# A change to a kernel

A Trainium2 kernel in raw Bass. Each change is traced through the code before it is run; then its result is given, and at the end why.

## The reference

~~~python
import numpy as np
import jax
import jax.numpy as jnp
def _softmax(x, axis=-1):
    return jax.nn.softmax(x, axis=axis)
def _gelu(x):
    return jax.nn.gelu(x, approximate=True)
def _silu(x):
    return jax.nn.silu(x)
def _sigmoid(x):
    return jax.nn.sigmoid(x)
def _layernorm(x, axis=-1, eps=1e-05):
    m = jnp.mean(x, axis=axis, keepdims=True)
    v = jnp.var(x, axis=axis, keepdims=True)
    return (x - m) / jnp.sqrt(v + eps)
def _scatter_add(tgt, idx, src, axis=0):
    return tgt.at[idx].add(src)
def _segment_sum(src, seg, n):
    return jax.ops.segment_sum(src, seg, n)
kernel_name = 'mk_lm_tower_d1_tok_ids256_r4_24edc1'
def setup_inputs(seed: int=0):
    np.random.seed(seed)
    _w = jnp.asarray
    def _rec_inputs():
        import jax
        import jax.numpy as jnp
        _rk = jax.random.key(seed)
        x = jax.random.randint(jax.random.fold_in(_rk, 1), (64, 128), 0, 256, jnp.int32)
        fside_BS_t = jax.random.uniform(jax.random.fold_in(_rk, 21), (64, 128), jnp.float32, 0.0, 0.999994)
        return (x, fside_BS_t)
    x, fside_BS_t = _rec_inputs()
    def _L0_tok_setup():
        import jax, jax.numpy as jnp
        import numpy as np
        NUM_ACTIONS = 256
        EMBED_DIM = 64
        B, T = (64, 1024)
        key = jax.random.key(seed)
        k_a, k_t, k_w = jax.random.split(key, 3)
        actions = jax.random.randint(k_a, (B, T), 0, NUM_ACTIONS, dtype=jnp.int64 if jax.config.jax_enable_x64 else jnp.int32)
        t = jax.random.uniform(k_t, (B, T), dtype=jnp.float32)
        weight = jax.random.normal(k_w, (EMBED_DIM, NUM_ACTIONS), dtype=jnp.float32) * (1.0 / np.sqrt(NUM_ACTIONS))
        return {'actions': actions, 't': t, 'weight': weight}
    _L0_tok_all = _L0_tok_setup()
    _L0_tok_in = {k: v for k, v in _L0_tok_all.items() if k in ('weight',)}
    del _L0_tok_all
    def _L0_attn_setup():
        import jax, jax.numpy as jnp
        import numpy as np
        B, S, F, H = (4, 256, 64, 8)
        SCALE = float(F) ** 0.5
        key = jax.random.key(seed)
        ks = jax.random.split(key, 5)
        return {'q_input': jax.random.normal(ks[0], (B, S, F), dtype=jnp.float32), 'Wq': jax.random.normal(ks[1], (F, F * H), dtype=jnp.float32) * 0.02, 'Wk': jax.random.normal(ks[2], (F, F * H), dtype=jnp.float32) * 0.02, 'Wv': jax.random.normal(ks[3], (F, F * H), dtype=jnp.float32) * 0.02, 'Wo': jax.random.normal(ks[4], (F * H, F), dtype=jnp.float32) * 0.02}
    _L0_attn_all = _L0_attn_setup()
    _L0_attn_in = {k: v for k, v in _L0_attn_all.items() if k in ('Wq', 'Wk', 'Wv', 'Wo')}
    del _L0_attn_all
    def _L0_ffn_setup():
        import jax, jax.numpy as jnp
        import numpy as np
        E, D, H, TOP_K = (6, 64, 64, 2)
        ROUTER_H = D // 2
        key = jax.random.key(seed)
        ks = jax.random.split(key, 12)
        s = 1.0 / np.sqrt(D)
        sh = 1.0 / np.sqrt(H)
        sr = 1.0 / np.sqrt(ROUTER_H)
        return {'features': jax.random.normal(ks[0], (8, 1024, D), dtype=jnp.float32), 'router_w1': jax.random.uniform(ks[1], (D, ROUTER_H), jnp.float32, -s, s), 'router_b1': jnp.zeros((ROUTER_H,), jnp.float32), 'router_w2': jax.random.uniform(ks[2], (ROUTER_H, E), jnp.float32, -sr, sr), 'router_b2': jnp.zeros((E,), jnp.float32), 'expert_w1': jax.random.uniform(ks[3], (E, D, H), jnp.float32, -s, s), 'expert_b1': jnp.zeros((E, H), jnp.float32), 'expert_w2': jax.random.uniform(ks[4], (E, H, H), jnp.float32, -sh, sh), 'expert_b2': jnp.zeros((E, H), jnp.float32), 'expert_w3': jax.random.uniform(ks[5], (E, H, D), jnp.float32, -sh, sh), 'expert_b3': jnp.zeros((E, D), jnp.float32)}
    _L0_ffn_all = _L0_ffn_setup()
    _L0_ffn_in = {k: v for k, v in _L0_ffn_all.items() if k in ('router_w1', 'router_b1', 'router_w2', 'router_b2', 'expert_w1', 'expert_b1', 'expert_w2', 'expert_b2', 'expert_w3', 'expert_b3')}
    del _L0_ffn_all
    return {'x': x, 'fside_BS_t': fside_BS_t, 'L0_tok_weight': _L0_tok_in['weight'], 'L0_attn_Wq': _L0_attn_in['Wq'], 'L0_attn_Wk': _L0_attn_in['Wk'], 'L0_attn_Wv': _L0_attn_in['Wv'], 'L0_attn_Wo': _L0_attn_in['Wo'], 'L0_ffn_router_w1': _L0_ffn_in['router_w1'], 'L0_ffn_router_b1': _L0_ffn_in['router_b1'], 'L0_ffn_router_w2': _L0_ffn_in['router_w2'], 'L0_ffn_router_b2': _L0_ffn_in['router_b2'], 'L0_ffn_expert_w1': _L0_ffn_in['expert_w1'], 'L0_ffn_expert_b1': _L0_ffn_in['expert_b1'], 'L0_ffn_expert_w2': _L0_ffn_in['expert_w2'], 'L0_ffn_expert_b2': _L0_ffn_in['expert_b2'], 'L0_ffn_expert_w3': _L0_ffn_in['expert_w3'], 'L0_ffn_expert_b3': _L0_ffn_in['expert_b3']}
def reference(x, fside_BS_t, L0_tok_weight, L0_attn_Wq, L0_attn_Wk, L0_attn_Wv, L0_attn_Wo, L0_ffn_router_w1, L0_ffn_router_b1, L0_ffn_router_w2, L0_ffn_router_b2, L0_ffn_expert_w1, L0_ffn_expert_b1, L0_ffn_expert_w2, L0_ffn_expert_b2, L0_ffn_expert_w3, L0_ffn_expert_b3):
    import jax
    import jax.numpy as jnp
    def _L0_tok_ref(actions, t, weight):
        import jax, jax.numpy as jnp
        import numpy as np
        NUM_ACTIONS = 256
        EMBED_DIM = 64
        B, T = (64, 1024)
        return jnp.take(weight.T, actions, axis=0)
    def _L0_attn_ref(q_input, Wq, Wk, Wv, Wo):
        import jax, jax.numpy as jnp
        import numpy as np
        B, S, F, H = (4, 256, 64, 8)
        SCALE = float(F) ** 0.5
        b, s, f = q_input.shape
        h = Wq.shape[1] // f
        q = (q_input.reshape(b * s, f) @ Wq).reshape(b, s, f, h)
        k = (q_input.reshape(b * s, f) @ Wk).reshape(b, s, f, h)
        v = (q_input.reshape(b * s, f) @ Wv).reshape(b, s, f, h)
        qkt = jnp.einsum('bifh,bjfh->bijh', q, k)
        attn = jax.nn.sigmoid(qkt * SCALE)
        wv = jnp.einsum('bijh,bjfh->bifh', attn, v)
        wv = wv.reshape(b * s, f * h)
        out = jax.nn.relu(wv @ Wo)
        return out.reshape(b, s, f)
    def _L0_ffn_ref(features, router_w1, router_b1, router_w2, router_b2, expert_w1, expert_b1, expert_w2, expert_b2, expert_w3, expert_b3):
        import jax, jax.numpy as jnp
        import numpy as np
        E, D, H, TOP_K = (6, 64, 64, 2)
        ROUTER_H = D // 2
        rh = jax.nn.relu(features @ router_w1 + router_b1)
        expert_logits = jax.nn.softmax(rh @ router_w2 + router_b2, axis=-1)
        top_w, top_i = jax.lax.top_k(expert_logits, TOP_K)
        routing_weights = jax.nn.softmax(top_w, axis=-1)
        h1 = jax.nn.relu(jnp.einsum('bsd,edh->bseh', features, expert_w1) + expert_b1)
        h2 = jax.nn.relu(jnp.einsum('bseh,ehf->bsef', h1, expert_w2) + expert_b2)
        expert_out = jnp.einsum('bsef,efo->bseo', h2, expert_w3) + expert_b3
        sel = jnp.take_along_axis(expert_out, top_i[:, :, :, None], axis=2)
        combined = jnp.sum(sel * routing_weights[..., None], axis=2)
        return combined
    h = _L0_tok_ref(x, fside_BS_t, L0_tok_weight)
    h = h + _L0_attn_ref(_layernorm(h, axis=-1), L0_attn_Wq, L0_attn_Wk, L0_attn_Wv, L0_attn_Wo)
    h = h + _L0_ffn_ref(_layernorm(h, axis=-1), L0_ffn_router_w1, L0_ffn_router_b1, L0_ffn_router_w2, L0_ffn_router_b2, L0_ffn_expert_w1, L0_ffn_expert_b1, L0_ffn_expert_w2, L0_ffn_expert_b2, L0_ffn_expert_w3, L0_ffn_expert_b3)
    return h
_drawn_inputs = setup_inputs
def setup_inputs(seed=0):
    import zlib
    import numpy as np
    out = dict(_drawn_inputs(seed))
    spreads = {'L0_ffn_router_b1': (0.0, 0.1),
     'L0_ffn_router_b2': (0.0, 0.1),
     'L0_ffn_expert_b1': (0.0, 0.307),
     'L0_ffn_expert_b2': (0.0, 0.1),
     'L0_ffn_expert_b3': (0.0, 0.1)}
    factors = {}
    for name, (base, spread) in spreads.items():
        noise = np.random.default_rng([zlib.crc32(name.encode()), seed]).standard_normal(out[name].shape)
        drawn = base * np.exp(spread * noise) if base else spread * noise
        out[name] = jnp.asarray(drawn.astype(out[name].dtype))
    for name, factor in factors.items():
        out[name] = (out[name] * factor).astype(out[name].dtype)
    return out
~~~

## The kernel

This version passes the check below. Parts that the changes do not touch are left out, as marked.

~~~python
from contextlib import ExitStack
import concourse.bass as bass
from concourse import mybir
F32 = mybir.dt.float32
F32R = mybir.dt.float32r
BF16 = mybir.dt.bfloat16
I32 = mybir.dt.int32
ALU = mybir.AluOpType
ACT = mybir.ActivationFunctionType
AX = mybir.AxisListType
P = 128
D = 64
HEADS = 8
NV = 256
VK = NV // P
NB = 64
S = 128
E = 6
PAIRS = E // 2
EPS = 1e-5
SCALE = float(D) ** 0.5
CG = 8
# ... lines 23 to 30 left out
NC = 16
# ... lines 32 to 39 left out
TB = 8
STEPS = NB // TB
TOK = TB * S
# ... lines 43 to 58 stand in the diff
        def sem(name):
            return ctx.enter_context(nc.semaphore(name))
        def sb(name, shape, dt=F32, where=ctx):
            return where.enter_context(nc.sbuf_tensor(name, shape, dt))
        PS = ctx.enter_context(nc.psum_tensor("PS", [P, 8, 512], F32))
        cst = sb("cst", [P, C_END])
        ident = cst[:, C_ID:C_ID + P]
# ... lines 66 to 70 left out
        rb2_s = sb("rb2_s", [P, E])
        R1 = sb("R1", [P, D // 2])
        R2 = sb("R2", [P, 4 * E])
        W1s = sb("W1s", [P, E * D])
# ... lines 75 to 81 stand in the diff
        A = sb("A", [P, NG // 2, NV], F32, att)
        VOr = sb("VOr", [P, NG // 2, D], F32, att)
# ... lines 84 to 94 stand in the diff
        Gs = [sb(f"Gs{i}", [P, QT, 2 * NV], F32, att) for i in range(GS_RING)]
        O1 = [sb(f"O1{i}", [P, 512], F32, att) for i in range(2)]
        rem = sb("rem", [P, VK, NB, FB], F32, att)
        G2 = [sb(f"G2{i}", [P, FB, NV], F32, att) for i in range(2)]
# ... lines 99 to 122 left out
        st = sb("st", [P, 4, TB])
        X2 = [sb(f"X2{i}", [P, HT]) for i in range(RING)]
        RH = sb("RH", [P, TOK // 4])
        lg = sb("lg", [P, TB, E])
        lead, beats = sb("lead", [P, TB, E, E]), sb("beats", [P, TB, E, E])
        rank = sb("rank", [P, TB, E])
        ex, second, g1, both = (sb(n, [P, TB, E]) for n in ("ex", "second", "g1", "both"))
        gate = sb("gate", [P, D])
# ... lines 131 to 138 stand in the diff
        Y = [sb(f"Y{i}", [P, TB, D]) for i in range(2)]
        ld_tab, ld_c, ld_x, ld_k, ld_q, ld_v, ld_o = (sem(n) for n in (
            "ld_tab", "ld_c", "ld_x", "ld_k", "ld_q", "ld_v", "ld_o"))
        ld_r, ld_w1, ld_b, ld_w2, ld_w3 = (sem(n) for n in ("ld_r", "ld_w1", "ld_b", "ld_w2", "ld_w3"))
        ln0, ln0_pool, const_ready, nT_ps, nT_sb, x_bits = (sem(n) for n in (
            "ln0", "ln0_pool", "const_ready", "nT_ps", "nT_sb", "x_bits"))
        ld_ids, ids_ok, ids_st = sem("ld_ids"), sem("ids_ok"), sem("ids_st")
        k_ps, k_act, k_dve, t_ps, t_act, t_dve = (sem(n) for n in ("k_ps", "k_act", "k_dve", "t_ps", "t_act", "t_dve"))
        wvo_ps, wvo_sb, vo_ps, vo_sb = (sem(n) for n in ("wvo_ps", "wvo_sb", "vo_ps", "vo_sb"))
        vo_st, vo_ld = [sem(f"vo_st{k}") for k in range(VK)], [sem(f"vo_ld{k}") for k in range(VK)]
        oh_ready, cnt_ps, cnt_sb, cnt_ld = sem("oh_ready"), sem("cnt_ps"), sem("cnt_sb"), sem("cnt_ld")
        lg_ps, a_ready = sem("lg_ps"), sem("a_ready")
        bias_ps, sel_dve, bias_dve = sem("bias_ps"), sem("sel_dve"), sem("bias_dve")
        bd_ready, g_ps, gs_act, gs_dve = (sem(n) for n in ("bd_ready", "g_ps", "gs_act", "gs_dve"))
        sent = [[sem(f"sent{i}{j}") for j in range(4)] for i in range(GS_RING)]
        o_ps, o_sb, ot_ps, h_tab = (sem(n) for n in ("o_ps", "o_sb", "ot_ps", "h_tab"))
        x_ld = [sem(f"x_ld{i}") for i in range(2)]
        oh_b, h_ps, h_sb = sem("oh_b"), sem("h_ps"), sem("h_sb")
        rem_ok, mid_ok, lo_ok, cut_dve, cut_pool = (sem(n) for n in ("rem_ok", "mid_ok", "lo_ok", "cut_dve", "cut_pool"))
        ln_dve, ln_act, ln_pool = sem("ln_dve"), sem("ln_act"), sem("ln_pool")
        x_ps, x_sb, rh_ps, rh_sb = (sem(n) for n in ("x_ps", "x_sb", "rh_ps", "rh_sb"))
        rl_ps, rt_dve, ex_act, gate_ready, gt_ps, gt_sb = (sem(n) for n in (
# ... lines 161 to 170 stand in the diff
        B_G, B_LG, B_O, B_OT = 0, 4, 4, 6
        B_H, B_X, B_L1, B_L2, B_Y = 0, 1, 3, 5, 7
        C_RL = TOK // 4
        def x_load(eng, i):
            eng.dma_start(xb[i % 2][:], ids_dram[:, i * TOK:(i + 1) * TOK].broadcast_to([P, TOK]))\
# ... lines 176 to 211 left out
        def over(ap, n):
            return ap.unsqueeze(2).broadcast_to([ap.shape[0], ap.shape[1], n])
# ... lines 214 to 218 left out
        def _(sp):
            sp.dma_start(table[:], tab.rearrange("(k p) d -> p k d", p=P)).then_inc(ld_tab, 16)
            sp.dma_start(cst[:], consts).then_inc(ld_c, 16)
# ... lines 222 to 227 left out
            sp.dma_start(rb2_s[:], rb2.broadcast_to([P, E])).then_inc(ld_r, 16)
            sp.dma_start(W1s[:], w1).then_inc(ld_w1, 16)
            for k in range(VK):
# ... lines 231 to 233 left out
                for u in range(2):
                    src = vo_dram[k * P:(k + 1) * P].rearrange("(g u c) h f -> u (c h) g f", u=2, c=CG)[u]
                    sp.dma_start(VOr[u * D:(u + 1) * D, k * UG:(k + 1) * UG, :], src).then_inc(vo_ld[k], 16)
            sp.wait_ge(ids_ok, 1)
            sp.dma_start(ids_dram.rearrange("o (b s) -> (o b) s", s=S), ids_b[:]).then_inc(ids_st, 16)
            sp.wait_ge(cnt_sb, 2)
            for u in range(2):
                sp.dma_start(cnt[:, :, u * BH:(u + 1) * BH],
                             cnt_l[32 * u:32 * u + NC].rearrange("a (n k) b -> a n k b", k=VK)).then_inc(cnt_ld, 16)
# ... lines 243 to 251 left out
            for i in range(STEPS + LAG):
                if i < STEPS:
                    if i + 4 < STEPS:
                        sp.wait_ge(oh_b, VK * (i + 3))
                        x_load(sp, i + 4)
                    sp.wait_ge(gt_sb, i + 1)
                    if i >= RING:
# ... lines 259 to 284 stand in the diff
                    sp.dma_start(out[s * TB:(s + 1) * TB].rearrange("t p f -> p t f"),
                                 Y[s % 2][:]).then_inc(y_st[s % 2], 16)
            for i in range(2):
                sp.wait_ge(y_st[i], 16 * (STEPS // 2))
        @block.gpsimd
        def _(pool):
# ... lines 291 to 295 left out
            pool.tensor_scalar(lnt[:, 2, :], lnt[:, 1, :], 1.0 / D, EPS, ALU.mult, ALU.add).then_inc(ln0_pool, 1)
# ... lines 297 to 303 left out
            def cut(i):
                pool.tensor_tensor(rem_s[1][:], last_of(Htab[:], i), last_of(upper(Htab[:]), i), ALU.subtract)\
                    .then_inc(cut_pool, 1)
                pool.wait_ge(cut_pool, 3 * i - 2)
                pool.tensor_copy(last_of(Hmid[:], i), rem_s[1][:]).then_inc(cut_pool, 1)
                pool.wait_ge(cut_pool, 3 * i - 1)
                pool.tensor_tensor(last_of(Hlo[:], i), rem_s[1][:], last_of(Hmid[:], i), ALU.subtract)\
                    .then_inc(cut_pool, 1)
# ... lines 312 to 349 stand in the diff
            act.dma_start(xt_i[:], x_t).then_inc(ld_x, 16)
            act.dma_start(ids_i[:], x_flat.rearrange("o (b s) -> (o b) s", s=S)).then_inc(ld_ids, 16)
            act.dma_start(wvt_s[:], wvt.rearrange("(q p) d -> p q d", p=P)).then_inc(ld_v, 16)
            act.dma_start(wo_s[:], wo.rearrange("p (h o) -> p h o", o=D)).then_inc(ld_o, 16)
            act.dma_start(b1_s[:], b1).then_inc(ld_b, 16)
            act.dma_start(b2_s[:], b2).then_inc(ld_b, 16)
            act.dma_start(b3_s[:], b3).then_inc(ld_b, 16)
            act.dma_start(W3s[:], w3.rearrange("(q p) o -> p q o", p=P)).then_inc(ld_w3, 16)
# ... lines 358 to 360 left out
            for odd in range(2):
                act.activation(WVO[:, odd::2, :], PS[:, 5 + 2 * odd, 0:4 * D].rearrange("p (h o) -> p h o", o=D),
                               ACT.Copy).then_inc(wvo_sb, 1)
            act.wait_ge(nT_ps, 1)
            act.activation(nT[:], PS[:, 6, 0:NV], ACT.Copy).then_inc(nT_sb, 1)
            def vo_out(k):
                act.wait_ge(vo_ps, k + 1)
                act.activation(VOs[:, k, :], PS[:, 6 + k, :], ACT.Copy).then_inc(vo_sb, 1)
            vo_out(0)
            act.wait_ge(k_ps, 2)
            act.activation(kT[:, 1::2, :], PS[:, 1, :].rearrange("p (q c) -> p q c", c=NV), ACT.Copy).then_inc(k_act, 1)
# ... lines 372 to 386 left out
            def middle(p, k):
                b0, b1 = PARTS[p][1:]
                act.wait_ge(rem_ok, VK * p + k + 1)
                act.activation(part_of_table(Hmid[:], p, k), rem[:, k, b0:b1], ACT.Copy).then_inc(mid_ok, 1)
            scores(0)
            scores(1)
            for n in range(UNITS):
                for j in (0, 1):
# ... lines 395 to 397 left out
                    act.activation(Gs[n % GS_RING][:, j, :], PS[:, B_G + j, :], ACT.Copy).then_inc(gs_act, 1)
# ... lines 399 to 416 left out
            def relu1(s, q):
                act.wait_ge(l1_ps, PAIRS * s + q + 1)
                if s >= 1:
                    act.wait_ge(l2_ps, PAIRS * (s - 1) + q + 1)
                for u in range(2):
                    ins = act.activation(H1[q][:, u * HT:(u + 1) * HT], PS[:, B_L1 + u, :], ACT.Relu,
                                         bias=b1_s[:, u, q:q + 1])
                ins.then_inc(h1_sb, 1)
            def take_h(i):
                act.wait_ge(h_ps, i + 1)
                if i >= H_RING:
# ... lines 428 to 438 stand in the diff
            def rows_out(i):
                act.wait_ge(x_ps, i + 1)
                if i >= RING:
                    act.wait_ge(l1_ps, PAIRS * (i - RING + 1))
                act.activation(X2[i % RING][:], PS[:, B_X, :], ACT.Copy).then_inc(x_sb, 1)
            def hidden_out(i):
# ... lines 445 to 447 left out
                act.activation(RH[:].rearrange("p (u k) -> p u k", u=2), PS[:, B_X:B_X + 2, 0:S], ACT.Relu, bias=rb1_s[:, 0:1]).then_inc(rh_sb, 1)
            def gates_out(i):
# ... lines 450 to 455 stand in the diff
            middle(3, 0)
            take_h(0)
# ... lines 458 to 461 left out
            act.activation(rt[:, 5, :], mhalf[:], ACT.Exp)
# ... lines 463 to 466 left out
            for i in range(STEPS + LAG):
# ... lines 468 to 475 left out
                if i + 2 < STEPS:
# ... lines 477 to 479 left out
                if a:
                    act.wait_ge(rt_dve, RT * i + 11)
                    act.activation(rt[:, 5, :], rt[:, 4, :], ACT.Exp).then_inc(ex_act, 1)
                if s > 0:
# ... lines 484 to 491 stand in the diff
                    rows_out(i + 1)
                if i == 0:
                    gates_out(0)
                    for u in range(2):
                        act.wait_ge(over_ps, u + 1)
                        act.activation(WB[0][:, 0, u * HT:(u + 1) * HT], PS[:, (B_Y, B_H)[u], :], ACT.Copy)\
# ... lines 498 to 501 left out
                if b:
                    act.wait_ge(l3_ps, s + 1)
                    act.activation(OT[:], PS[:, B_Y, :], ACT.Copy).then_inc(ot_sb, 1)
# ... lines 505 to 507 left out
        def _(pe):
            pe.wait_ge(ld_v, 16)
            pe.wait_ge(ld_o, 16)
            for h in range(HEADS):
                rows = slice(D * (h % 2), D * (h % 2) + D)
                for u in range(2):
                    ins = pe.matmul(PS[u * D:(u + 1) * D, 5 + 2 * (h % 2), h // 2 * D:(h // 2 + 1) * D],
                                    wvt_s[rows, h // 2, :], wo_s[rows, h, :], start=True, stop=True,
                                    skip_group_check=True)
# ... lines 517 to 522 left out
            def values(k):
                pe.wait_ge(nT_sb, 1)
                pe.wait_ge(wvo_sb, 2)
                rows = slice(D * k, D * k + D)
# ... lines 527 to 530 left out
            for q in range(4):
                rows = slice(D * (q % 2), D * (q % 2) + D)
# ... lines 533 to 540 left out
            for h in range(HEADS):
                rows = slice(D * (h % 2), D * (h % 2) + D)
# ... lines 543 to 549 left out
            def logits(r):
# ... lines 551 to 554 left out
                for x in range(2):
                    for u in range(2):
                        for j in range(2):
                            rows = slice(D * j, D * j + D)
# ... lines 559 to 562 left out
            def counts():
                pe.wait_ge(oh_ready, 2)
                pe.wait_ge(a_ready, 3)
                for b in range(BH):
                    for u in range(2):
                        ins = pe.matmul(PS[32 * u:32 * u + NC, 5, b * NC:(b + 1) * NC], OHa[:, u * BH + b, :],
                                        OHb[:, u * BH + b, :], start=True, stop=True)
                ins.then_inc(cnt_ps, 1)
            def bias():
                pe.wait_ge(sel_dve, 1)
# ... lines 573 to 579 stand in the diff
                r = n % UPF
                if n < UPF:
                    pe.wait_ge(a_ready, r + 1)
                for w in range(2):
                    for x in range(UH):
                        for i in BANK_ORDER:
                            if n >= 1 and w == 0 and x == 0:
                                pe.wait_ge(gs_dve if i >= 2 else gs_act, 2 * (n - 1) + i % 2 + 1)
                            rows = slice(32 * i, 32 * i + 32)
# ... lines 589 to 593 left out
            def contract(m, halves):
                fg, j = divmod(m, 4)
                if m == 0:
                    pe.wait_ge(cnt_ld, 32)
                    pe.wait_ge(bias_dve, 1)
# ... lines 599 to 658 left out
            for m in range(4 * (NF - 1), 4 * NF):
                contract(m, (1,))
                if m % 4:
                    turn(m - 1)
            turn(4 * NF - 1)
# ... lines 664 to 670 stand in the diff
                    pe.wait_ge(lo_ok, VK * (NF - 1))
                    pe.wait_ge(h_tab, NF * 4 * VK)
                    pe.wait_ge(cut_dve, 3)
                else:
                    pe.wait_ge(cut_pool, 3 * i)
                if i * TB == FIRST:
# ... lines 677 to 679 left out
                if i >= 3:
                    pe.wait_ge(gt_sb, i - 2)
# ... lines 682 to 692 left out
            def turn_rows(i):
                pe.wait_ge(ln_dve, 4 * i + 4)
                if i > LAG:
                    pe.wait_ge(h2_sb, PAIRS * (i - LAG))
# ... lines 697 to 699 left out
            def hidden(i):
# ... lines 701 to 706 left out
                for j in range(4):
                    for u in range(2):
                        rows = slice(u * D, (u + 1) * D)
# ... lines 710 to 719 left out
            def turn_gates(i):
                pe.wait_ge(gate_ready, i + 1)
                if i >= 1:
                    pe.wait_ge(gt_sb, i)
                pe.wait_ge(h_sb, min(i + 3, STEPS))
                pe.transpose(PS[0:D, B_H, 0:P], gate[:], ident).then_inc(gt_ps, 1)
            def gates_over(u):
                if u == 1:
                    pe.wait_ge(gt_sb, 1)
# ... lines 729 to 735 stand in the diff
                if PAIRS * s + q >= 1:
                    pe.wait_ge(h1_sb, PAIRS * s + q)
                if s == 0 and q == 0:
                    pe.wait_ge(ld_w1, 16)
                for u, e in ((0, 0), (1, 1), (0, 1), (1, 0)):
                    rows = slice(u * D, (u + 1) * D)
                    ins = pe.matmul(PS[e * D:(e + 1) * D, B_L1 + u, :], W1s[rows, q * P + e * D:q * P + (e + 1) * D],
                                    X2[s % RING][rows, :], start=True, stop=True, skip_group_check=True)
                ins.then_inc(l1_ps, 1)
            def layer2(s, q):
                pe.wait_ge(h1_sb, PAIRS * s + q + 1)
                if s == 0 and q == 0:
                    pe.wait_ge(ld_w2, 32)
                if q == 2:
                    pe.wait_ge(rh_sb, min(s + LAG + 1, STEPS))
                    pe.wait_ge(rt_dve, RT * min(s + LAG, STEPS - 1) + 1)
                elif PAIRS * s + q >= 1:
                    pe.wait_ge(h2_sb, PAIRS * s + q)
                for u, e in ((0, 0), (0, 1), (1, 1), (1, 0)):
                    rows = slice((u ^ e) * D, (u ^ e) * D + D)
                    ins = pe.matmul(PS[e * D:(e + 1) * D, l2_bank(q) + u, :], W2s[rows, q, e, :],
                                    H1[q][rows, u * HT:(u + 1) * HT], start=True, stop=True, skip_group_check=True)
                ins.then_inc(l2_ps, 1)
            def layer3(s, q):
                pe.wait_ge(h2_sb, PAIRS * s + q + 1)
                if q == 0:
                    if s >= 1:
                        pe.wait_ge(y_sb, s)
                for u in range(2):
# ... lines 765 to 773 stand in the diff
                for j in range(4):
                    ins = pe.transpose(PS[:, B_Y, j * P:(j + 1) * P], OT[:, j * P:(j + 1) * P], ident)
                ins.then_inc(y_ps, 1)
            pe.wait_ge(gs_dve, 2 * UNITS)
            keep_warm(7)
            gather(0)
            keep_warm(4)
            gather(1)
            keep_warm(16)
            turn_rows(0)
# ... lines 784 to 786 left out
            for i in range(STEPS + LAG):
# ... lines 788 to 823 left out
        def _(dve):
            dve.wait_ge(ld_tab, 16)
            dve.tensor_reduce(lnt[:, 0, :], table[:], AX.X, ALU.add).then_inc(ln0, 1)
            dve.wait_ge(ln0, 1)
            dve.scalar_tensor_tensor(out=xc0[:], in0=lnt[:, 0, :].unsqueeze(2).broadcast_to([P, VK, D]),
                                     scalar=-1.0 / D, in1=table[:], op0=ALU.mult, op1=ALU.add).then_inc(ln0, 1)
            dve.wait_ge(ln0, 2)
            dve.tensor_tensor(sq0[:], xc0[:], xc0[:], ALU.mult).then_inc(ln0, 1)
            dve.wait_ge(ln0, 3)
            dve.tensor_reduce(lnt[:, 1, :], sq0[:], AX.X, ALU.add).then_inc(ln0, 1)
            dve.wait_ge(ln0_pool, 2)
            for u in range(2):
                dve.tensor_tensor(nn0[:, :, u, :], xc0[:], lnt[:, 3, :].unsqueeze(2).broadcast_to([P, VK, D]),
                                  ALU.mult).then_inc(ln0, 1)
# ... lines 838 to 851 left out
                dve.wait_ge(t_ps, n)
                dve.tensor_copy(head_pair(TS[:], b),
                                PS[:, T_BANKS[b], :].rearrange("p (h g c) -> p h g c", h=2, c=CG)).then_inc(t_dve, 1)
# ... lines 855 to 862 stand in the diff
                fg, r = divmod(n, UPF)
                if fg == 0 and r % 2 == 0:
                    dve.wait_ge(vo_ld[r // 2], 32)
# ... lines 866 to 868 left out
                dve.tensor_tensor(BD[n % BD_RING][:], vo.unsqueeze(2).broadcast_to([P, UH, QT, FB]),
                                  cst[:, C_MASK:C_MASK + QT].unsqueeze(1).unsqueeze(3).broadcast_to([P, UH, QT, FB]),
                                  ALU.mult).then_inc(bd_ready, 1)
            def counts_out():
                dve.wait_ge(cnt_ps, 1)
                for u in range(2):
                    dve.tensor_copy(cnt_l[32 * u:32 * u + NC],
                                    PS[32 * u:32 * u + NC, 5, :].rearrange("a (b n) -> a n b", n=NC)).then_inc(cnt_sb, 1)
            def table_rows(m, b0=0, b1=NB):
                fg, j = divmod(m, 4)
                dve.wait_ge(ot_ps, m + 1)
                for k in range(VK):
                    o = Htab[:, k].rearrange("p b (f2 u f) -> p f2 u f b", u=2, f=FB // 2)[:, fg, :, 2 * j:2 * j + 2, :]
                    e = table[:, k].rearrange("p (f2 u f) -> p f2 u f", u=2, f=FB // 2)[:, fg, :, 2 * j:2 * j + 2]
                    src = PS[:, B_OT + m % 2, :].rearrange("p (f k u b) -> p k u f b", k=VK, u=2, b=NB)[:, k]
# ... lines 884 to 906 stand in the diff
                if q >= 1:
                    dve.wait_ge(lo_ok, VK * (q - 1) + k + 1)
                dve.tensor_tensor(rem[:, k, b0:b1], part_of_table(Htab[:], p, k), part_of_table(upper(Htab[:]), p, k),
                                  ALU.subtract).then_inc(rem_ok, 1)
            def low(p, k):
                b0, b1 = PARTS[p][1:]
                dve.wait_ge(mid_ok, VK * p + k + 1)
                dve.tensor_tensor(part_of_table(Hlo[:], p, k), rem[:, k, b0:b1], part_of_table(Hmid[:], p, k),
                                  ALU.subtract).then_inc(lo_ok, 1)
# ... lines 916 to 967 left out
            def cut():
                dve.wait_ge(h_tab, NF * 4 * VK)
                dve.tensor_tensor(rem_s[0][:], last_of(Htab[:], 0), last_of(upper(Htab[:]), 0), ALU.subtract)\
                   .then_inc(cut_dve, 1)
                dve.wait_ge(cut_dve, 1)
                dve.tensor_copy(last_of(Hmid[:], 0), rem_s[0][:]).then_inc(cut_dve, 1)
                dve.wait_ge(cut_dve, 2)
                dve.tensor_tensor(last_of(Hlo[:], 0), rem_s[0][:], last_of(Hmid[:], 0), ALU.subtract)\
                   .then_inc(cut_dve, 1)
            def centre(i):
# ... lines 978 to 980 left out
                dve.scalar_tensor_tensor(out=xc[:], in0=over(st[:, 0, :], D), scalar=-1.0 / D,
                                         in1=H2[i % H_RING][:], op0=ALU.mult, op1=ALU.add).then_inc(ln_dve, 1)
            def variance(i):
                dve.wait_ge(ln_act, i + 1)
                dve.tensor_reduce(st[:, 1, :], sq[:], AX.X, ALU.add).then_inc(ln_dve, 1)
            def normalise(i):
                dve.wait_ge(ln_pool, 2 * i + 2)
# ... lines 988 to 992 left out
            def gate2(s, q):
                dve.wait_ge(l2_ps, PAIRS * s + q + 1)
                dve.wait_ge(wb_ld[s % RING][q], wb_count(s, q))
                if s >= 1 and q == 0:
                    dve.wait_ge(l3_ps, s)
                dve.scalar_tensor_tensor(out=H2g[q][:], in0=two_banks(l2_bank(q)), scalar=nb2_s[:, q:q + 1],
                                         in1=WB[s % RING][:, q, :], op0=ALU.max, op1=ALU.mult).then_inc(h2_sb, 1)
# ... lines 1000 to 1036 left out
            def gates(i):
                n = RT * i
                dve.wait_ge(ex_act, 2 * i + 2)
                count_it(dve.scalar_tensor_tensor(out=g1[:], in0=rank[:], scalar=1.0, in1=over(rt[:, 5, :], E),
                                                  op0=ALU.is_equal, op1=ALU.mult))
                then(dve.tensor_scalar(rt[:, 6, :], rt[:, 5, :], 1.0, None, ALU.add), n + 13)
                count_it(dve.reciprocal(rt[:, 7, :], rt[:, 6, :]))
                then(dve.scalar_tensor_tensor(out=both[:], in0=rank[:], scalar=0.0, in1=g1[:],
# ... lines 1045 to 1051 stand in the diff
                if s >= 2:
                    dve.wait_ge(y_st[s % 2], 16 * (s // 2))
                dve.tensor_tensor(Y[s % 2][:].rearrange("p (u j) o -> p u j o", u=2),
                                  PS[:, B_Y, :].rearrange("p (j u o) -> p u j o", u=2, o=D),
                                  H2[s % H_RING][:].rearrange("p (u j) o -> p u j o", u=2), ALU.add).then_inc(y_sb, 1)
            cut()
            dve.memset(gate[:, TB * E:D], 0.0)
# ... lines 1059 to 1105 left out
def shape_constants():
    import numpy as np
    c = np.zeros((P, C_END), np.float32)
    p = np.arange(P)
    c[:, C_ID:C_ID + P] = np.eye(P)
# ... lines 1111 to 1124 stand in the diff
        for r in range(2):
            for m in range(QT):
                for i in range(4 * QT):
# ... lines 1128 to 1131 left out
def kernel(x, fside_BS_t, L0_tok_weight, L0_attn_Wq, L0_attn_Wk, L0_attn_Wv, L0_attn_Wo,
           L0_ffn_router_w1, L0_ffn_router_b1, L0_ffn_router_w2, L0_ffn_router_b2,
           L0_ffn_expert_w1, L0_ffn_expert_b1, L0_ffn_expert_w2, L0_ffn_expert_b2,
           L0_ffn_expert_w3, L0_ffn_expert_b3):
    import numpy as np
    from concourse import bacc
    from concourse.bass_utils import run_bass_kernel_spmd
    x = np.asarray(x)
# ... lines 1140 to 1149 stand in the diff
    rw2 = np.zeros((P, 4 * E), np.asarray(L0_ffn_router_w2).dtype)
    for j in range(4):
        rw2[32 * j:32 * j + 32, j * E:(j + 1) * E] = np.asarray(L0_ffn_router_w2)
    arrays = {
        "x_flat": x.reshape(1, NB * S),
# ... lines 1155 to 1161 left out
        "rw1": np.tile(np.asarray(L0_ffn_router_w1), (2, 1)),
        "rb1": np.tile(np.asarray(L0_ffn_router_b1), 4).reshape(P, 1),
# ... lines 1164 to 1174 left out
    for name in _NAMES:
        arrays[name] = np.ascontiguousarray(arrays[name])
        args.append(nc.dram_tensor(name, arrays[name].shape, mybir.dt.from_np(arrays[name].dtype),
                                   kind="ExternalInput").ap())
# ... lines 1179 to 1182 left out
~~~

## The check

Each version is built for the chip and then run in the instruction-level simulator with its race detector on. The run must end, and the outputs must be finite and agree with the reference within bounds. A version can fail by a data race, a semaphore race, a deadlock, NaN or inf, wrong values, a read of memory that it has not written, or a refusal by the build. The simulator fills memory that was never written with NaN and refuses most reads of bytes that still belong to an earlier tile. The race detector takes semaphore waits and drains, with what follows from them, as order. Queue order serves between TensorE's matmuls and transposes, except in the row-tile case below; on another engine it does not order a compute instruction's write after an earlier compute instruction's read, whatever the distance. It also counts as data races, when nothing orders them, two engines on one PSUM bank and 32-partition quadrant, reads included; two matmuls from different row tiles of one tiling mode into one bank and quadrant; and two Pool instructions in which different Q7 cores both read or both write the same 16 partitions, the cores being counted from each operand's start partition. A wait on an engine's compute instruction covers its earlier compute instructions. Most reads of SBUF or PSUM bytes last written under another tensor's name are refused, padding included.

## Change 1, to the kernel above

~~~diff
--- before.py
+++ after.py
@@ -43,16 +43,19 @@
 HT = TOK // 2
 RT = 15
 LAG = 1
+Z = 3
+GROWS = 2 * Z * Z * E
 RING = 4
 H_RING = 5
 C_ID, C_IOTA, C_MASK, C_SEL, C_BM, C_TIE, C_CA, C_CB, C_END = (
-    0, 128, 130, 138, 138 + 192, 334, 370, 370 + NC, 370 + 2 * NC)
+    0, 128, 130, 138, 156, 161, 197, 197 + NC, 197 + 2 * NC)
 A_BITS, B_BITS = 0x33, 0xCC
 def home(r, m):
     return 4 * (m // 2) + 2 * r + m % 2
 def build(nc, x_flat, x_t, consts, tab, wk, wqt, wvt, wo, rw1, rb1, rw2, rb2,
           w1, b1, w2, b2, w3, b3, out):
     vo_dram = nc.dram_tensor("vo_scratch", (NV, HEADS, D), F32, kind="Internal").ap()
+    parts_dram = nc.dram_tensor("parts_scratch", (RING, Z * E, TOK), BF16, kind="Internal").ap()
     gate_dram = nc.dram_tensor("gate_scratch", (RING, E, TOK), F32, kind="Internal").ap()
     ids_dram = nc.dram_tensor("ids_scratch", (1, NB * S), BF16, kind="Internal").ap()
     with ExitStack() as ctx:
@@ -75,7 +78,7 @@
         b1_s, nb2_s = sb("b1_s", [P, 2, PAIRS]), sb("nb2_s", [P, PAIRS])
         W2s = sb("W2s", [P, PAIRS, 2, D])
         W3s = sb("W3s", [P, PAIRS, D])
-        BB = sb("BB", [D, 2, D], F32R)
+        BB = sb("BB", [GROWS, 2, D], BF16)
         mhalf, spare = sb("mhalf", [P, TB]), sb("spare", [P, TB])
         xb = [sb(f"xb{i}", [P, TOK], BF16) for i in range(2)]
         att = ExitStack()
@@ -84,11 +87,10 @@
         BD = [sb(f"BD{i}", [P, UH, QT, FB], F32, att) for i in range(BD_RING)]
         ids_i, ids_b = sb("ids_i", [NB, S], I32, att), sb("ids_b", [NB, S], BF16, att)
         b2_s = sb("b2_s", [P, PAIRS], F32, att)
-        b3_s = sb("b3_s", [D, D], F32, att)
-        b3f = sb("b3f", [D, D], F32, att)
-        b3hi, b3lo = sb("b3hi", [D, D], F32R, att), sb("b3lo", [D, D], F32, att)
-        b3t = sb("b3t", [D, 2, D], F32, att)
-        selb2 = sb("selb2", [P, PAIRS, D], F32, att)
+        b3_s = sb("b3_s", [GROWS, D], F32, att)
+        b3f, b3r, b3t = (sb(n, [GROWS, D], F32, att) for n in ("b3f", "b3r", "b3t"))
+        b3p = [sb(f"b3p{z}", [GROWS, D], BF16, att) for z in range(Z)]
+        selb2 = sb("selb2", [P, PAIRS, GROWS], F32, att)
         lnt = sb("lnt", [P, 6, VK], F32, att)
         nT = sb("nT", [P, NV], F32, att)
         cnt = sb("cnt", [P, VK, NB], F32, att)
@@ -131,8 +133,9 @@
         rt = sb("rt", [P, 8, TB])
         GT = [sb(f"GT{i}", [TB * E, P]) for i in range(2)]
         WB = [sb(f"WB{i}", [P, PAIRS, TOK]) for i in range(RING)]
-        GG = [sb(f"GG{i}", [D, HT]) for i in range(RING)]
-        GP = sb("GP", [D, HT], F32R)
+        GR = sb("GR", [TB * E, P])
+        GZ = [sb(f"GZ{i}", [TB * E, Z, P], BF16) for i in range(2)]
+        GP = [sb(f"GP{i}", [GROWS, HT], BF16) for i in range(RING)]
         H1 = [sb(f"H1{q}", [P, TOK]) for q in range(PAIRS)]
         H2g = [sb(f"H2g{q}", [P, TOK]) for q in range(PAIRS)]
         OT = sb("OT", [P, HT])
@@ -161,10 +164,10 @@
             "rl_ps", "rt_dve", "ex_act", "gate_ready", "gt_ps", "gt_sb"))
         gate_st = [sem(f"gate_st{i}") for i in range(2)]
         wb_ld = [[sem(f"wb_ld{i}{q}") for q in range(PAIRS)] for i in range(RING)]
-        gg_ld = [sem(f"gg_ld{i}") for i in range(RING)]
+        gp_ld = [sem(f"gp_ld{i}") for i in range(RING)]
+        parts_ok, parts_st = sem("parts_ok"), [sem(f"parts_st{i}") for i in range(2)]
         lower_done = sem("lower_done")
         over_ps, over_sb = sem("over_ps"), sem("over_sb")
-        gg_zero, gp_hi, gp_ready = sem("gg_zero"), sem("gp_hi"), sem("gp_ready")
         l1_ps, h1_sb, l2_ps, h2_sb, l3_ps, ot_sb, y_ps, y_sb = (sem(n) for n in (
             "l1_ps", "h1_sb", "l2_ps", "h2_sb", "l3_ps", "ot_sb", "y_ps", "y_sb"))
         y_st = [sem(f"y_st{i}") for i in range(2)]
@@ -259,26 +262,26 @@
                         for q in range(PAIRS):
                             if wb_count(i - RING, q):
                                 sp.wait_ge(wb_ld[i % RING][q], wb_count(i - RING, q))
-                        sp.wait_ge(gg_ld[i % RING], 128 * (i // RING))
-                    sp.dma_start(gate_dram[i % RING].rearrange("e (t k) -> t e k", k=S),
+                        sp.wait_ge(gp_ld[i % RING], 32 * (i // RING))
+                    sp.dma_start(gate_dram[i % RING].rearrange("e (t k) -> (e t) k", k=S),
                                  GT[i % 2][:]).then_inc(gate_st[i % 2], 16)
+                    sp.wait_ge(parts_ok, 4 * (i + 1))
+                    sp.dma_start(parts_dram[i % RING].rearrange("(z e) (t k) -> (e t) z k", z=Z, k=S),
+                                 GZ[i % 2][:]).then_inc(parts_st[i % 2], 16)
                     sp.wait_ge(gate_st[i % 2], 16 * (i // 2 + 1))
                     if i >= RING:
                         sp.wait_ge(h2_sb, PAIRS * (i - RING + 1))
-                        sp.wait_ge(gp_ready, i - RING + 1)
                     for q in range(i == 0, PAIRS):
                         for e in range(2):
                             src = gate_dram[i % RING][2 * q + e:2 * q + e + 1].broadcast_to([D, TOK])
                             sp.dma_start(WB[i % RING][e * D:(e + 1) * D, q, :], src).then_inc(wb_ld[i % RING][q], 16)
-                    if i == 0:
-                        sp.wait_ge(gg_zero, RING)
-                    for w in range(2):
-                        for u in range(2):
-                            for z in range(2):
-                                sp.dma_start(
-                                    GG[i % RING][32 * w + 12 * u + 6 * z:32 * w + 12 * u + 6 * z + 6, :],
-                                    gate_dram[i % RING][:, u * HT:(u + 1) * HT],
-                                ).then_inc(gg_ld[i % RING], 16)
+                    sp.wait_ge(parts_st[i % 2], 16 * (i // 2 + 1))
+                    if i >= RING:
+                        sp.wait_ge(l3_ps, i - RING + 1)
+                    for u in range(2):
+                        src = parts_dram[i % RING][:, u * HT:(u + 1) * HT]
+                        sp.dma_start(GP[i % RING][u * Z * Z * E:(u + 1) * Z * Z * E, :],
+                                     src.unsqueeze(0).broadcast_to([Z, Z * E, HT])).then_inc(gp_ld[i % RING], 16)
                 if i >= LAG:
                     s = i - LAG
                     sp.wait_ge(y_sb, s + 1)
@@ -312,38 +315,44 @@
             def normalise(i):
                 pool.wait_ge(ln_dve, 4 * i + 3)
                 pool.wait_ge(cut_pool, 3 * min(i + 1, STEPS - 1))
-                if i - 2 >= LAG:
-                    pool.wait_ge(gp_ready, i - 1 - LAG)
+                if i >= 2:
+                    pool.wait_ge(parts_ok, 4 * (i - 1))
                 pool.tensor_scalar(st[:, 2, :], st[:, 1, :], EPS, None, ALU.add).then_inc(ln_pool, 1)
                 pool.wait_ge(ln_pool, 2 * i + 1)
                 pool.tensor_tensor(st[:, 3, :], st[:, 2, :], mhalf[:], ALU.pow).then_inc(ln_pool, 1)
-            def gates_lo(s):
-                pool.wait_ge(gp_hi, s + 1)
-                pool.wait_ge(ln_pool, 2 * min(s + LAG + 2, STEPS))
-                if s + LAG + 1 >= STEPS:
-                    pool.wait_ge(gp_ready, s)
-                pool.tensor_tensor(GP[32:D], GG[s % RING][32:D], GP[32:D].bitcast(F32), ALU.subtract)\
-                    .then_inc(gp_ready, 1)
+            def gate_parts(i):
+                n = 4 * i
+                pool.wait_ge(gt_sb, i + 1)
+                pool.wait_ge(ln_pool, 2 * min(i + 2, STEPS))
+                if i == 0:
+                    pool.wait_ge(cut_pool, 9)
+                else:
+                    pool.wait_ge(parts_ok, n)
+                if i >= 2:
+                    pool.wait_ge(parts_st[i % 2], 16 * (i // 2))
+                g, z = GT[i % 2], GZ[i % 2]
+                pool.tensor_copy(z[:, 0], g[:]).then_inc(parts_ok, 1)
+                pool.wait_ge(parts_ok, n + 1)
+                pool.tensor_tensor(GR[:], g[:], z[:, 0], ALU.subtract).then_inc(parts_ok, 1)
+                pool.wait_ge(parts_ok, n + 2)
+                pool.tensor_copy(z[:, 1], GR[:]).then_inc(parts_ok, 1)
+                pool.wait_ge(parts_ok, n + 3)
+                pool.tensor_tensor(z[:, 2], GR[:], z[:, 1], ALU.subtract).then_inc(parts_ok, 1)
             cut(1)
             pool.wait_ge(cut_pool, 3)
-            for i in range(RING):
-                pool.memset(GG[i][:], 0.0).then_inc(gg_zero, 1)
-            pool.wait_ge(gg_zero, RING)
             normalise(0)
             pool.wait_ge(ln_pool, 2)
             pool.wait_ge(h_tab, NF * 4 * VK + VK)
             cut(2)
-            for i in range(STEPS + LAG):
-                s = i - LAG
+            for i in range(STEPS):
                 if i + 1 < STEPS:
                     normalise(i + 1)
-                if s >= 0:
-                    gates_lo(s)
-                if i + 3 < STEPS:
-                    if s >= 0:
-                        pool.wait_ge(gp_ready, s + 1)
-                    else:
-                        pool.wait_ge(ln_pool, 2 * (i + 2))
+                if i == 0:
+                    pool.wait_ge(ln_pool, 4)
+                    cut(3)
+                gate_parts(i)
+                if i >= 1 and i + 3 < STEPS:
+                    pool.wait_ge(parts_ok, 4 * (i + 1))
                     cut(i + 3)
         @block.scalar
         def _(act):
@@ -428,11 +437,6 @@
                     act.wait_ge(y_sb, i - H_RING + 1)
                 act.activation(H2[i % H_RING][:].rearrange("p t f -> p (t f)"), PS[:, B_H, :], ACT.Copy)\
                    .then_inc(h_sb, 1)
-            def gates_hi(s):
-                act.wait_ge(gg_ld[s % RING], 128 * (s // RING + 1))
-                if s >= 1:
-                    act.wait_ge(l3_ps, s)
-                act.activation(GP[:], GG[s % RING][:], ACT.Copy).then_inc(gp_hi, 1)
             def squares(i):
                 act.wait_ge(ln_dve, 4 * i + 2)
                 act.activation(sq[:], xc[:], ACT.Square, scale=1.0 / SCALE).then_inc(ln_act, 1)
@@ -450,6 +454,7 @@
                 act.wait_ge(gt_ps, i + 1)
                 if i >= 2:
                     act.wait_ge(gate_st[i % 2], 16 * (i // 2))
+                    act.wait_ge(parts_ok, 4 * (i - 2) + 2)
                 act.activation(GT[i % 2][:], PS[0:TB * E, B_H, 0:P], ACT.Copy).then_inc(gt_sb, 1)
             act.wait_ge(ld_b, 48)
             act.wait_ge(ld_r, 64)
@@ -484,8 +489,6 @@
                     relu1(s, 2)
                 if a and b:
                     gates_out(i)
-                if b:
-                    gates_hi(s)
                 if 1 <= s + 1 < STEPS:
                     relu1(s + 1, 0)
                 if ahead:
@@ -573,7 +576,7 @@
                 pe.wait_ge(ld_w3, 16)
                 pe.wait_ge(a_ready, 4)
                 for q in range(PAIRS):
-                    ins = pe.matmul(PS[0:D, 6, 0:D], selb2[:, q, :], W3s[:, q, :], start=(q == 0), stop=(q == 2))
+                    ins = pe.matmul(PS[0:GROWS, 6, 0:D], selb2[:, q, :], W3s[:, q, :], start=(q == 0), stop=(q == 2))
                 ins.then_inc(bias_ps, 1)
             def unit(n):
                 pe.wait_ge(bd_ready, n + 1)
@@ -664,7 +667,7 @@
             def keep_warm(n):
                 any_bits = cst[:].bitcast(BF16)
                 for _ in range(n):
-                    pe.matmul(PS[:, B_L1, :], any_bits[:, 0:P], any_bits[:, P:P + 512], start=True, stop=True)
+                    pe.matmul(PS[:, B_L1, 0:448], any_bits[:, 0:P], any_bits[:, 0:448], start=True, stop=True)
             def gather(i):
                 pe.wait_ge(oh_b, VK * (i + 1))
                 if i == 0:
@@ -729,7 +732,7 @@
                 for j in range(4):
                     for e in range(2):
                         ins = pe.matmul(PS[e * D:(e + 1) * D, (B_Y, B_H)[u], j * P:(j + 1) * P],
-                                        gate[:, (4 * u + j) * E + e:(4 * u + j) * E + e + 1].broadcast_to([P, D]), ident,
+                                        gate[:, e * TB + 4 * u + j:e * TB + 4 * u + j + 1].broadcast_to([P, D]), ident,
                                         start=True, stop=True, skip_group_check=True)
                 ins.then_inc(over_ps, 1)
             def layer1(s, q):
@@ -765,9 +768,10 @@
                     ins = pe.matmul(PS[u * D:(u + 1) * D, B_Y, :], W3s[:, q, :], H2g[q][:, u * HT:(u + 1) * HT],
                                     start=(q == 0), stop=False, skip_group_check=True)
                 if q == PAIRS - 1:
-                    pe.wait_ge(gp_ready, s + 1)
-                    ins = pe.matmul(PS[:, B_Y, :], BB[:].rearrange("p u o -> p (u o)"), GP[:], start=False, stop=True,
-                                    skip_group_check=True)
+                    pe.wait_ge(gp_ld[s % RING], 32 * (s // RING + 1))
+                    for u in range(2):
+                        ins = pe.matmul(PS[u * D:(u + 1) * D, B_Y, :], BB[:, u, :], GP[s % RING][:],
+                                        start=False, stop=True, skip_group_check=True)
                     ins.then_inc(l3_ps, 1)
             def turn_out(s):
                 pe.wait_ge(ot_sb, s + 1)
@@ -855,8 +859,9 @@
             def bias_rows():
                 dve.wait_ge(ld_b, 48)
                 for q in range(PAIRS):
-                    ins = dve.tensor_scalar(selb2[:, q, :], cst[:, C_SEL + q * D:C_SEL + (q + 1) * D], b2_s[:, q:q + 1],
-                                            None, ALU.mult)
+                    ins = dve.tensor_scalar(selb2[:, q, :].rearrange("p (r e) -> p r e", e=E),
+                                            cst[:, C_SEL + q * E:C_SEL + (q + 1) * E].unsqueeze(1)
+                                            .broadcast_to([P, 2 * Z * Z, E]), b2_s[:, q:q + 1], None, ALU.mult)
                 ins.then_inc(sel_dve, 1)
                 dve.tensor_scalar(nb2_s[:], b2_s[:], -1.0, None, ALU.mult).then_inc(sel_dve, 1)
             def bd(n):
@@ -884,23 +889,31 @@
                     dve.tensor_tensor(o[:, :, :, b0:b1], src[:, :, :, b0:b1],
                                       e.unsqueeze(3).broadcast_to([P, 2, 2, b1 - b0]), ALU.add).then_inc(h_tab, 1)
             def mixture_weights(n):
+                def column(c):
+                    return cst[0:GROWS, C_BM + c:C_BM + c + 1]
                 if n == 0:
                     dve.wait_ge(bias_ps, 1)
-                    dve.tensor_tensor(b3f[:], PS[0:D, 6, 0:D], b3_s[:], ALU.add).then_inc(bias_dve, 1)
+                    dve.tensor_tensor(b3f[:], PS[0:GROWS, 6, 0:D], b3_s[:], ALU.add).then_inc(bias_dve, 1)
                     dve.wait_ge(bias_dve, 1)
-                    dve.tensor_copy(b3hi[:], b3f[:]).then_inc(bias_dve, 1)
+                    dve.tensor_copy(b3p[0][:], b3f[:]).then_inc(bias_dve, 1)
                 if n == 1:
                     dve.wait_ge(bias_dve, 2)
-                    dve.tensor_tensor(b3lo[:], b3f[:], b3hi[:].bitcast(F32), ALU.subtract).then_inc(bias_dve, 1)
+                    dve.tensor_tensor(b3r[:], b3f[:], b3p[0][:], ALU.subtract).then_inc(bias_dve, 1)
+                    dve.wait_ge(bias_dve, 3)
+                    dve.tensor_copy(b3p[1][:], b3r[:]).then_inc(bias_dve, 1)
+                if n == 2:
+                    dve.wait_ge(bias_dve, 4)
+                    dve.tensor_tensor(b3p[2][:], b3r[:], b3p[1][:], ALU.subtract).then_inc(bias_dve, 1)
+                    dve.tensor_scalar(b3t[:], b3p[0][:], column(0), None, ALU.mult).then_inc(bias_dve, 1)
+                if n == 3:
+                    for z in (1, 2):
+                        dve.wait_ge(bias_dve, 5 + z)
+                        dve.scalar_tensor_tensor(out=b3t[:], in0=b3p[z][:], scalar=column(z), in1=b3t[:],
+                                                 op0=ALU.mult, op1=ALU.add).then_inc(bias_dve, 1)
+                if n == 4:
+                    dve.wait_ge(bias_dve, 8)
                     for u in range(2):
-                        dve.tensor_scalar(b3t[:, u, :], b3hi[:].bitcast(F32), cst[0:D, C_BM + u:C_BM + u + 1], None,
-                                          ALU.mult).then_inc(bias_dve, 1)
-                if n == 2:
-                    dve.wait_ge(bias_dve, 5)
-                    for u in range(2):
-                        dve.scalar_tensor_tensor(out=BB[:, u, :], in0=b3lo[:],
-                                                 scalar=cst[0:D, C_BM + 2 + u:C_BM + 3 + u], in1=b3t[:, u, :],
-                                                 op0=ALU.mult, op1=ALU.add).then_inc(bias_dve, 1)
+                        dve.tensor_scalar(BB[:, u, :], b3t[:], column(Z + u), None, ALU.mult).then_inc(bias_dve, 1)
             def remainder(p, k):
                 q, b0, b1 = PARTS[p]
                 dve.wait_ge(h_tab, VK * 4 * (q + 1))
@@ -1045,7 +1058,7 @@
                                               op0=ALU.is_equal, op1=ALU.add), n + 15)
                 if i >= 1:
                     dve.wait_ge(gt_ps, i)
-                dve.tensor_tensor(gate[:, 0:TB * E].rearrange("p (t e) -> p t e", e=E), both[:], over(rt[:, 7, :], E),
+                dve.tensor_tensor(gate[:, 0:TB * E].rearrange("p (e t) -> p t e", t=TB), both[:], over(rt[:, 7, :], E),
                                   ALU.mult).then_inc(gate_ready, 1)
             def result(s):
                 dve.wait_ge(y_ps, s + 1)
@@ -1111,14 +1124,13 @@
     for k in range(VK):
         c[:, C_IOTA + k] = p + k * P
     c[p, C_MASK + (p // HEADS) % QT] = 1
-    for w in range(2):
-        for u in range(2):
-            for z in range(2):
-                for e in range(E):
-                    row = 32 * w + 12 * u + 6 * z + e
-                    c[(e % 2) * D:(e % 2 + 1) * D, C_SEL + (e // 2) * D + row] = 1
-                    c[row, C_BM + 2 * z + u] = 1
+    for u in range(2):
+        for z in range(Z):
+            rows = slice((u * Z + z) * Z * E, (u * Z + z + 1) * Z * E)
+            c[rows, C_BM + z] = 1
+            c[rows, C_BM + Z + u] = 1
     for e in range(E):
+        c[(e % 2) * D:(e % 2 + 1) * D, C_SEL + (e // 2) * E + e] = 1
         for f in range(E):
             c[:, C_TIE + e * E + f] = 0.0 if f < e else 1.2e-38 if f > e else 3e38
     for k in range(VK):
@@ -1140,10 +1152,7 @@
     head_rows = {n: np.asarray(w).reshape(D, D, HEADS).transpose(2, 1, 0).reshape(HEADS * D, D)
                  for n, w in (("q", L0_attn_Wq), ("v", L0_attn_Wv))}
     wo = np.asarray(L0_attn_Wo).reshape(D, HEADS * D)
-    b3_rows = np.zeros((D, D), np.asarray(L0_ffn_expert_b3).dtype)
-    for w in range(2):
-        for k in range(4):
-            b3_rows[32 * w + 6 * k:32 * w + 6 * k + E] = np.asarray(L0_ffn_expert_b3)
+    b3_rows = np.tile(np.asarray(L0_ffn_expert_b3), (2 * Z * Z, 1))
     w1 = np.asarray(L0_ffn_expert_w1).transpose(1, 0, 2)
     b1 = np.asarray(L0_ffn_expert_b1)
     swapped = [e ^ 1 for e in range(E)]
~~~

### Trace

1. Hunks in order.
 - Constants: `Z = 3`, `GROWS` = 108, a narrower `cst`, and the DRAM scratch `parts_dram`.
 - Tensors: `BB` becomes bf16 [108,2,64]. The `b3*` set and `selb2` are resized. `GG` and the old `GP` give way to `GR`, `GZ` and a ring of `GP`.
 - Semaphores: `gp_ld`, `parts_ok` and `parts_st` replace `gg_ld`, `gg_zero`, `gp_hi` and `gp_ready`.
 - SP: stores the parts, then loads `GP` with two DMAs per step.
 - Pool: `gate_parts` replaces `gates_lo` and the memsets; the waits around the cuts change.
 - ACT: `gates_hi` goes; `gates_out` gains a wait.
 - PE: `bias` has 108 rows, `keep_warm` 448 columns, `gates_over` a new column order, and `layer3` two bf16 matmuls.
 - DVE: `bias_rows`, `mixture_weights` and the order of `gate` change.
 - Host: mask columns and `b3_rows`.

2. Columns of `cst`. C_SEL is 138 and needs 3·6 = 18, reaching 156. C_BM needs 3+2 = 5, reaching 161. C_TIE needs 36, reaching 197. CA and CB take 16 each, so C_END = 229. Nothing overlaps.

3. `keep_warm` reads bf16 columns 0:448 of 458, which is in bounds. They now cover C_TIE (f32 columns 161 to 196). Could 3e38 or a low half become inf or NaN? 1.2e-38 is about 0x0082AB1E, also finite. The stationary is columns 0:128, the high and low halves of 64 identity columns, so each output takes at most one moving value times 1.0 plus zeros. The largest output is 3e38, finite in fp32. The last columns are CA and CB, whose fill is left out; the names suggest small constants.

4. SBUF space. The post-attention set had `GG` 4·2048 + `GP` 2048 = 10240 bytes. It now has `GR` 512 + `GZ` 1536 + `GP` 4096 = 6144. The attention set grows by 400 bytes (2304 to 2704), while `cst` and `BB` shrink. Space is not the danger. The new tensors alias attention memory, but their first writes follow `gt_sb` 1, much later than the removed memsets. `H1[0]` begins 6144 bytes after the old `GG` start, inside the old GG/GP area; the later tensors move down 4096 bytes.

5. Bias rows. `selb2[:, q, :]` is viewed [P,18,6], its source a broadcast of C_SEL columns q·6..q·6+5. The host sets column (e//2)·6+e for expert e in half e%2, so row r of the matmul gives b2[r%6]·W3, matching `np.tile(b3, 18)`. The matmul writes 108 partitions of bank 6 in place of 64. Does that meet a new reader in quadrants 2 and 3? The `nT` and `vo_out` reads were already of `PS[:, 6, ...]`, all quadrants, and the order before `bias` comes from `pe.wait_ge(a_ready, 4)`, which still stands and does not depend on the quadrant. Later, `contract(0)` waits `bias_dve` 1, after the DVE read.

6. `mixture_weights` counts. n=0 gives 1, 2. n=1 waits 2, gives 3, waits 3, gives 4. n=2 waits 4, gives 5 (`b3p[2]`) and 6 (`b3t`). n=3 waits 6 giving 7, then waits 7 giving 8. n=4 waits 8, giving 9 and 10. Each read follows its write. The calls are in omitted lines; n=3 and n=4 must be reached, and the diff alters no call. `BB` reaches PE through `h2_sb`, a later DVE instruction that `layer3` waits on.

7. Arithmetic. A `GP` row is u·54 + r·18 + z·6 + e. `BB` selects bias part r by `column(r)` and the half by `column(Z+u)`. The nine products of three-part splits sum to gate·bias at about fp32 accuracy. Rows of the other half meet zeros in `BB`, and all 108 `GP` rows are written by the two loads, so no NaN enters.

8. Layout. `gate` is written "(e t)", so `GT` row = 8e+t. In DRAM e has stride 1024 and t 128, and 8·128 = 1024, so "(e t)" merges to one dimension of 48. `parts_dram` as "(e t) z k" also fits GZ [48,3,128]. `gates_over` reads e·8+4u+j, which agrees. The GP load pairs source [3,18,512] with destination [54,512]. Is unequal rank accepted? The `cnt` load already pairs [16,8,2,BH] with [128,2,BH], and here the element order agrees.

9. `layer3` group. Each half opens with `start=(q == 0)` on partitions u·64 and ends with a bf16 matmul at the same output, K = 108 from partition 0. The Trainium skill on PSUM limits the cleared bits to the bank and the quadrants written, so half 1's start spares half 0. Row position 0 is shared with the W3 matmuls, so no row-tile pair arises.

10. Pool counts. i=0: `normalise(1)`, wait `ln_pool` 4, `cut(3)` to `cut_pool` 9, then `gate_parts(0)` waits 9 and gives `parts_ok` 1..4. i=1: `normalise(2)` waits `cut_pool` 9 and `parts_ok` 4; `gate_parts(1)` gives 8; wait 8; `cut(4)`. That wait covers `cut(3)`, ordering the rewrite of `rem_s[1]`. i=12 runs `cut(15)`, total 45; `normalise(14)` and `normalise(15)` wait 45. i=15 waits `ln_pool` 32, all that exist. All new Pool operands start at partition 0, so core shares coincide.

11. Buffer reuse. `GR` is rewritten after `parts_ok` n, all earlier reads. `GZ[i%2]` also waits `parts_st` 16·(i//2), the store of i−2. `GT[i%2]` is rewritten after `gate_st` and `parts_ok` 4(i−2)+2, the subtract being its last Pool reader. `parts_dram` slot 0 at i=4 waits `gp_ld[0]` 32, both loads of step 0. `GP[0]` at i=4 waits `l3_ps` 1, its matmuls.

12. Semaphore races. `parts_st` gets its next increment only after `parts_ok` 4(i+1), past Pool's wait for i−2. The next `gp_ld` increment follows `l3_ps`, past PE's wait of 32·(s//4+1). Two DMAs share each slot, but only the full 32 is waited on. These close.

13. Deadlock. Could Pool at `gate_parts(i)` hold what step i needs? `gt_sb` i+1 comes from `gates_out(i)`. Formerly `normalise(i+2)` followed `gates_hi(i−1)`, itself after `gates_out(i)`; the dependence is thus the same, except that `normalise(2)` now follows `gates_out(0)`. ACT's `rows_out(1)` before it needs only `normalise(1)`, already issued. `gather(4)` needs `cut(4)`, behind `gt_sb` 2, which `gather` demands anyway. The DVE loop order is omitted, but the regular pattern holds no cycle.

14. Lost waits. `gates_hi` gave ACT `l3_ps` s and `gg_ld`; the `OT` write keeps `l3_ps` s+1 and `GT` keeps `gate_st`. PE lost `gp_ready`, replaced by `gp_ld`, whose chain runs through `parts_st` and Pool.

15. No fault was found. The riskiest new access is the `GP` ring load against the matmul reading it, closed by `sp.wait_ge(l3_ps, i - RING + 1)` and `pe.wait_ge(gp_ld[s % RING], 32 * (s // RING + 1))`. The remaining doubt lies in the omitted DVE calls and aliasing. A pass is forecast.

Verdict before the run: it passes the check (chance of passing: 77 in 100).

### Result

The version passed the check. It also gave the right result on a Trainium2 chip.

## Why change 1 passed

A near version produced NaN or inf:

~~~text
NonfiniteError: W1s has 26 nan elements, 0.15869140625%
~~~

From that version to this one:

~~~diff
--- before.py
+++ after.py
@@ -666,7 +666,7 @@
             turn(4 * NF - 1)
             def keep_warm(n):
-                any_bits = W1s[:].bitcast(BF16)
+                any_bits = cst[:].bitcast(BF16)
                 for _ in range(n):
-                    pe.matmul(PS[:, B_L1, :], any_bits[:, 0:P], any_bits[:, P:P + 512], start=True, stop=True)
+                    pe.matmul(PS[:, B_L1, 0:448], any_bits[:, 0:P], any_bits[:, 0:448], start=True, stop=True)
             def gather(i):
                 pe.wait_ge(oh_b, VK * (i + 1))
@@ -780,5 +780,4 @@
                 ins.then_inc(y_ps, 1)
             pe.wait_ge(gs_dve, 2 * UNITS)
-            pe.wait_ge(ld_w1, 16)
             keep_warm(7)
             gather(0)
~~~

The riskiest place is `keep_warm`, whose matmuls read fp32 bytes as bf16 only to keep TensorE busy. Shrinking `cst` to 229 columns leaves 458 bf16 columns, so the old moving slice `any_bits[:, P:P + 512]`, which ends at 640, no longer fits.

The near version turned to `W1s[:].bitcast(BF16)`, whose 384 fp32 columns give 768. The low half of a random fp32 weight is an arbitrary bf16 pattern, and about one in 256 has an all-ones exponent. The message's 26 elements at 0.15869140625% make a total of 16384 = 128·128, exactly the slice `any_bits[:, 0:P]`. Half of those elements are low halves, so about 32 such patterns are expected.

This version keeps `any_bits = cst[:].bitcast(BF16)` and narrows the read to `any_bits[:, 0:448]`. The printed constants there are zeros, ones, small integers and the tie values, and both halves of 3e38 and 1.2e-38 are finite in bf16.

The deciding rule comes from the message: the simulator refuses NaN in a matmul operand, even when the product is thrown away. `layer1` later overwrites that bank with `start=True`, so the near version's NaN would likely do no harm on a chip; not run.

The trace in hindsight. The forecast was right, and step 3 decided it by testing the half-word patterns now under `keep_warm`.

Step 10 is false in its last trips: "i=12 runs `cut(15)`, total 45" and "i=15 waits `ln_pool` 32". `STEPS = NB // TB` is 64 // 8 = 8. So i=4 runs `cut(7)`, total 21; `normalise(6)` and `normalise(7)` wait 21; and i=7 waits `ln_pool` 16. The counts still close.

Step 4 is inexact where it puts `H1[0]` 6144 bytes after the old `GG` start and moves the later tensors by 4096 bytes. `cst` (173 columns, 692 bytes) and `BB` (256 bytes) are allocated earlier and also shrink, so if tensors are placed in code order the whole set starts lower as well. The conclusion that space is not the danger is unchanged.

The fill of the CA and CB columns (step 3), the calls of `mixture_weights` (step 6), the aliasing with attention memory (step 4) and the DVE loop order (step 13) rested on left-out lines. The pass settles these doubts for the simulator, and the correct chip run agrees.

To carry over. When a matmul reads fp32 storage through a bf16 bitcast, even only to keep the engine busy, check that the slice fits the tensor and that every half-word it reads is finite; arbitrary fp32 weights do not guarantee this.
